# A change to a kernel

A Trainium2 kernel in raw Bass. Each change is traced through the code before it is run; then its result is given, and at the end why.

## The inputs

From the reference program:

~~~python
kernel_name = 'mk_lm_tower_d1_tok_ids256_r4_a9478b'
~~~

The reference program's inputs, by name, type and shape:

~~~text
x: int32 [128, 128]
L0_tok_emb_table: float32 [25001, 64]
L0_tok_geo_table: float32 [25001, 64]
L0_tok_visit_table: float32 [25001, 24]
L0_tok_w_item: float32 [64, 64]
L0_tok_b_item: float32 [64]
L0_tok_w_geo: float32 [64, 64]
L0_tok_b_geo: float32 [64]
L0_tok_w_visit: float32 [24, 64]
L0_tok_b_visit: float32 [64]
L0_tok_w_fuse: float32 [192, 64]
L0_tok_b_fuse: float32 [64]
L0_tok_ln_gamma: float32 [64]
L0_tok_ln_beta: float32 [64]
L0_attn_Wq: float32 [64, 64]
L0_attn_bq: float32 [64]
L0_attn_Wk: float32 [64, 64]
L0_attn_bk: float32 [64]
L0_attn_Wv: float32 [64, 64]
L0_attn_bv: float32 [64]
L0_attn_Wo: float32 [64, 64]
L0_attn_bo: float32 [64]
L0_ffn_attention_mask: float32 [8, 1, 1, 1024]
L0_ffn_wr: float32 [64, 1]
L0_ffn_br: float32 [1]
L0_ffn_w1: float32 [64, 256]
L0_ffn_b1: float32 [256]
L0_ffn_w2: float32 [256, 64]
L0_ffn_b2: float32 [64]
~~~

## The kernel

This version passes the check below. Parts that the changes do not touch are left out, as marked.

~~~python
from contextlib import ExitStack
import concourse.bass as bass
from concourse import mybir
F32 = mybir.dt.float32
F32R = mybir.dt.float32r
BF16 = mybir.dt.bfloat16
I32 = mybir.dt.int32
ALU = mybir.AluOpType
ACT = mybir.ActivationFunctionType
AX = mybir.AxisListType.X
P = 128
D = 64
VD = 24
FEAT = 2 * D + VD
HEADS = 4
HD = D // HEADS
HID = 4 * D
GB = 4
NG = P // GB
GT = GB * P
KEEP = P // 2 - 1
LN_EPS = 1e-5
SCALE = HD ** -0.5
LOWEST = -3.0e38
FIRST = 4
TAIL = P - GB * 4
PARTS = ((0, TAIL), (TAIL, P))
DVE_SUMS = ((0, 16), (16, 8), (24, 16), (40, 8), (48, 8), (56, 8), (TAIL, 8), (P - GB, GB))
POOL_SUMS = ((64, 8), (72, 8), (80, 8), (88, 8), (96, 8), (104, 8), (TAIL + 8, 4))
ACT_SCALES = (2, 5)
STORES = "DPDDPDDPPPDPDPD"
SPLIT_ROUNDS = 4
_COLS = [
# ... lines 34 to 43 left out
PACKED = _at
SPLIT = COL["w_1"][1]
def build(nc, ids, table, packed, out):
    with ExitStack() as ctx:
        def sb(name, shape, dt=F32):
            return ctx.enter_context(nc.sbuf_tensor(name, shape, dt))
        def sem(name):
            return ctx.enter_context(nc.semaphore(name))
# ... lines 52 to 69 left out
        R = sb("R", [P, P, D])
        Y = sb("Y", [P, P, D])
        W = sb("W", [P, P])
        idx = [sb(f"idx{p}", [P, GB], I32) for p in range(2)]
        G = [sb(f"G{p}", [P, GB, FEAT]) for p in range(2)]
# ... lines 75 to 97 left out
        V = [sb(f"V{p}", [P, GB, HEADS, HD + 1]) for p in range(2)]
# ... lines 99 to 119 left out
        bank = [ctx.enter_context(nc.psum_tensor(f"bank{n}", [P, 512], F32)) for n in range(8)]
# ... lines 121 to 129 left out
        S = {n: sem(n) for n in (
            "idx_ready", "gv_ready", "gt_ready", "vt_ready", "gt_out", "vt_out", "ig_ready", "vi_ready",
            "cat_ready", "catv_ready", "fu_ready", "fused_ready", "ft_ready",
            "st1_ready", "mv1_ready", "rs1_ready", "rm1_ready", "t1_ready",
            "u0_ready", "u_ready", "h1_ready", "st2_ready", "mv2_ready", "rs2_ready", "x2_ready",
            "x2h_ready", "x2s_ready", "xt_ready", "x2t_ready", "q_ready", "k_ready", "v_ready",
            "qm_ready", "qs_ready", "kh_ready", "kl_ready", "v_lo_ready", "v_out", "k_bd_in",
            "s_ready", "max_ready", "mt_ready", "max_t_ready", "max_row_in", "st_ready",
            "prob_ready", "pv_ready", "rsum_ready", "o_ready", "ot_ready", "o_t_ready", "wo_ready",
            "h2_ready", "st3_ready", "mv3_ready", "rs3_ready", "x3_ready", "x3h_ready",
            "x3s_ready", "xw_ready", "w_ready", "r_ready", "x3t_ready", "x3t_out", "f1_ready",
            "hid_ready", "f2_ready", "y_ready",
        )}
        wT_ready, topk_step, coefT_ready, cT_ready, coef_ready = (
# ... lines 144 to 148 left out
        passed = sem("passed")
        def wait(eng, name, per, g, k=None, alone=False):
            k = per if k is None else k
            if type(g) is int:
                if g < 0:
                    return
                if g >= NG:
                    g, k = NG - 1, per
            eng.wait_ge(S[name], g * per + k)
            if alone and type(g) is not int:
                eng.sem_inc(passed, 1)
        def on(g):
            return type(g) is not int or 0 <= g < NG
        def of(tile, g):
            return tile[:, bass.ds(g * GB, GB)]
        def pipeline(eng, step, ahead=2):
            turns = (NG - ahead - FIRST) // 2
            for i in range(-2, FIRST):
                step(i, i % 2, i // 2)
            with eng.Fori(0, turns) as t:
                for odd in range(2):
                    step(t * 2 + (FIRST + odd), odd, t + FIRST // 2)
            for i in range(FIRST + 2 * turns, NG + 2):
                step(i, i % 2, i // 2)
        def late(i):
            return type(i) is int and i >= NG
        def ffn_bank(d, n):
            return bank[2 - n] if late(d + 1) else bank[7 - n]
        def wo_bank(e):
            return bank[3] if late(e + 1) else bank[6]
        block = ctx.enter_context(nc.Block())
        @block.sync
        def _(sp):
# ... lines 182 to 185 left out
            def step(i, odd, half):
                b, c = i + 1, i
                if on(c):
                    wait(sp, "max_t_ready", 1, c)
                    wait(sp, "st_ready", GB, c - 1)
                    sp.dma_start(max_row[0:1, :, :].rearrange("p b (h q) -> p (b h) q", h=HEADS
                                                              ).bitcast(F32),
                                 max_t[:, :].bitcast(F32)).then_inc(S["max_row_in"], 16)
                if on(b):
                    wait(sp, "kh_ready", 1, b)
                    wait(sp, "s_ready", GB, b - 1)
                    for h in range(HEADS):
                        rows = slice(32 * h, 32 * h + 32)
                        sp.dma_start(k_bd[rows, :, h, :].bitcast(F32),
                                     k_hi[1 - odd][rows, :].rearrange("p (b k) -> p b k", b=GB
                                                                      ).bitcast(F32)
                                     ).then_inc(S["k_bd_in"], 16)
                    wait(sp, "st_ready", GB, b - 2)
                    for pair in range(2):
                        rows = slice(64 * pair, 64 * pair + 64)
                        sp.dma_start(k_pair[1 - odd][0:64, pair, :].bitcast(F32),
                                     k_hi[1 - odd][rows, :].bitcast(F32)
                                     ).then_inc(k_pair_in[1 - odd], 16)
                    wait(sp, "qs_ready", 1, b)
                    for h in range(HEADS):
                        rows = slice(32 * h, 32 * h + 32)
                        for part in range(2):
                            at = 64 * part + 32 * (h % 2)
                            sp.dma_start(q_bd[1 - odd][at:at + 32, :, h // 2, h % 2, :].bitcast(F32),
                                         q_s[rows, :].rearrange("p (b q) -> p b q", b=GB
                                                                ).bitcast(F32)
                                         ).then_inc(q_bd_in[1 - odd], 16)
                    wait(sp, "kl_ready", 1, b)
                    for pair in range(2):
                        rows = slice(64 * pair, 64 * pair + 64)
                        sp.dma_start(k_pair[1 - odd][64:P, pair, :].bitcast(F32),
                                     k_lo[1 - odd][rows, :].bitcast(F32)
                                     ).then_inc(k_pair_in[1 - odd], 16)
            pipeline(sp, step)
            def store(first, count):
                sp.dma_start(out[first:first + count, :, :].rearrange("b t d -> t b d"),
                             R[:, first:first + count, :]).then_inc(stored, 16)
# ... lines 228 to 239 left out
        def _(pool):
            def fetch(g, par):
                pool.tensor_copy(idx[par][:, :], of(idx_all, g)).then_inc(S["idx_ready"], 1)
                wait(pool, "idx_ready", 1, g, alone=True)
                wait(pool, "gt_ready", 1, g - 2, alone=True)
                wait(pool, "gv_ready", 1, g - 2, alone=True)
                wait(pool, "u_ready", 1, g - 2, alone=True)
                for b in range(GB):
                    pool.indirect_dma_start(
                        G[par][:, b, :], None, table,
                        bass.IndirectOffsetOnAxis(ap=idx[par][:, b:b + 1], axis=0),
                    ).then_inc(gathered[par], 16)
            def rstd(mv, rs, src, dst, g):
                wait(pool, src, 1, g, alone=True)
                pool.tensor_scalar(rs[:, :], mv[:, :, 1], LN_EPS, None, ALU.add
                                   ).then_inc(S[dst], 1)
                wait(pool, dst, 2, g, 1, alone=True)
                pool.tensor_tensor(rs[:, :], rs[:, :], minus_half[:, :], ALU.pow
                                   ).then_inc(S[dst], 1)
            def visit(g, par, g_half):
                pool.wait_ge(gathered[par], g_half * 64 + 64)
                wait(pool, "vt_ready", 1, g - 1, alone=True)
                pool.tensor_copy(gv[:, :, :], G[par][:, :, 2 * D:FEAT]).then_inc(S["gv_ready"], 1)
            pool.wait_ge(ids_ready, 2)
# ... lines 264 to 275 left out
            def add_routed(n):
                first, count = POOL_SUMS[n]
                part = slice(first, first + count)
                pool.tensor_tensor(Y[:, part, :], Y[:, part, :],
                                   coef[:, part].unsqueeze(2).to_broadcast([P, count, D]),
                                   ALU.mult).then_inc(pool_scaled, 1)
                pool.wait_ge(pool_scaled, n + 1)
                pool.tensor_tensor(R[:, part, :], R[:, part, :], Y[:, part, :], ALU.add
                                   ).then_inc(pool_summed, 1)
            def step(i, odd, half):
                a, d, nxt = i + 2, i - 2, i + 3
                if on(d):
                    rstd(mv3, rs3, "mv3_ready", "rs3_ready", d)
                if on(nxt):
                    fetch(nxt, 1 - odd)
                if on(d):
                    wait(pool, "x3_ready", 1, d, alone=True)
                    wait(pool, "w_ready", 1, d - 1, alone=True)
                    pool.tensor_tensor(xw[:, :, :], x3[:, :, :],
                                       w["wr"].unsqueeze(1).to_broadcast([P, GB, D]), ALU.mult
                                       ).then_inc(S["xw_ready"], 1)
                    pool.tensor_tensor(of(R, d), of(R, d), x3[:, :, :], ALU.add
                                       ).then_inc(S["r_ready"], 1)
                if on(a):
                    wait(pool, "h1_ready", 1, a - 1, alone=True)
                    pool.tensor_tensor(
                        u0[:, :, :], of(valid, a).unsqueeze(2).to_broadcast([P, GB, D]),
                        b_tenth[:, :].unsqueeze(1).to_broadcast([P, GB, D]), ALU.mult
                    ).then_inc(S["u0_ready"], 1)
                    wait(pool, "u0_ready", 1, a, alone=True)
                    pool.tensor_tensor(u[:, :, :], u0[:, :, :], G[odd][:, :, 0:D], ALU.add
                                       ).then_inc(S["u_ready"], 1)
                if on(nxt):
                    visit(nxt, 1 - odd, half + 1 + odd)
                if on(a):
                    rstd(mv1, rs1, "mv1_ready", "rs1_ready", a)
                    wait(pool, "rs1_ready", 2, a, alone=True)
                    pool.tensor_tensor(rs1[:, :], rs1[:, :], of(valid, a), ALU.mult
                                       ).then_inc(S["rm1_ready"], 1)
                if on(a):
                    rstd(mv2, rs2, "mv2_ready", "rs2_ready", a)
                if type(i) is int and i >= NG - 1:
                    pool.wait_ge(coef_ready, 1)
                    wait(pool, "y_ready", 1, TAIL // GB - 1)
                    for n in {NG - 1: (0,), NG: (1,), NG + 1: (2, 3, 4, 5)}[i]:
                        add_routed(n)
            pipeline(pool, step, ahead=3)
            pool.wait_ge(coef_ready, 2)
            wait(pool, "y_ready", 1, NG - 2)
            add_routed(len(POOL_SUMS) - 1)
        @block.scalar
        def _(act):
            def scale_routed(n):
                act.wait_ge(coef_ready, 1)
                wait(act, "y_ready", 1, TAIL // GB - 1)
                first, count = DVE_SUMS[n]
                for q in range(first, first + count):
                    last = act.activation(Y[:, q, :], Y[:, q, :], ACT.Copy, scale=coef[:, q:q + 1])
                last.then_inc(act_scaled, 1)
            act.wait_ge(consts_ready, 1)
            act.wait_ge(zeros_ready, 3)
            def attention_out(e):
                wait(act, "ot_ready", 1, e)
                wait(act, "wo_ready", 1, e - 1)
                act.activation(o_t[:, :], bank[5][:, 0:GT // 2].bitcast(BF16), ACT.Copy
                               ).then_inc(S["o_t_ready"], 1)
            def step(i, odd, half):
                a, b, c, e, d = i + 2, i + 1, i, i - 1, i - 2
                if on(a):
                    wait(act, "gt_ready", 1, a)
                    act.activation(ig_in[:, :], bank[4][:, :], ACT.Copy).then_inc(S["gt_out"], 1)
                    wait(act, "vt_ready", 1, a)
                    act.activation(vi_in[0:GB * VD, :], bank[5][0:GB * VD, 0:P], ACT.Copy
                                   ).then_inc(S["vt_out"], 1)
                    wait(act, "ig_ready", 1, a)
                    act.activation(cat[:, :], bank[6][:, :], ACT.Gelu, bias=w["b_ig"]
                                   ).then_inc(S["cat_ready"], 1)
                    wait(act, "vi_ready", 1, a)
                    act.activation(catv[:, :], bank[7][:, 0:2 * P], ACT.Gelu, bias=w["b_vi"]
                                   ).then_inc(S["catv_ready"], 1)
                if on(a):
                    wait(act, "fu_ready", 1, a)
                    wait(act, "ft_ready", 1, a - 1)
                    act.activation(fused[:, :], bank[6][:, 0:2 * P], ACT.Gelu, bias=w["b_fu"]
                                   ).then_inc(S["fused_ready"], 1)
                if on(b):
                    wait(act, "xt_ready", 1, b)
                    wait(act, "v_ready", 1, b - 1)
                    act.activation(x2t[:, :], bank[4][:, :], ACT.Copy).then_inc(S["x2t_ready"], 1)
                if on(c):
                    wait(act, "mt_ready", 1, c)
                    wait(act, "max_row_in", 16, c - 1)
                    act.activation(max_t[:, :], bank[0][0:GB * HEADS, 0:P], ACT.Copy
                                   ).then_inc(S["max_t_ready"], 1)
                if on(b):
                    wait(act, "q_ready", 1, b)
                    wait(act, "qs_ready", 1, b - 1)
                    act.activation(q_mask[:, :].bitcast(F32R), bank[4][:, :], ACT.Identity,
                                   bias=bq_lo[:, :], scale=w["lo_row"]).then_inc(S["qm_ready"], 1)
                if late(i):
                    scale_routed(ACT_SCALES[i - NG])
                if on(d):
                    wait(act, "x3t_ready", 1, d)
                    act.activation(x3t[:, :], ffn_bank(d, 0)[:, :], ACT.Copy
                                   ).then_inc(S["x3t_out"], 1)
                if on(e) and late(i):
                    attention_out(e)
                if on(b):
                    wait(act, "k_ready", 1, b)
                    if on(b - 2):
                        act.wait_ge(k_pair_in[1 - odd], (half + odd) * 64)
                    wait(act, "k_bd_in", 64, b - 2)
                    act.activation(k_hi[1 - odd][:, :], bank[3][:, :], ACT.Identity,
                                   bias=w["b_k"]).then_inc(S["kh_ready"], 1)
                if on(d):
                    wait(act, "f2_ready", 1, d - 1)
                    for m in range(2):
                        wait(act, "f1_ready", 2, d, m + 1)
                        act.activation(hid[:, m, :], ffn_bank(d, m)[:, :], ACT.Gelu_apprx_tanh,
                                       bias=w["b_1"][:, m:m + 1]).then_inc(S["hid_ready"], 1)
                for s in range(GB):
                    if on(c):
                        wait(act, "pv_ready", 1, c - 1)
                        wait(act, "st_ready", GB, c, s + 1)
                        act.activation(prob[:, s, :, :].rearrange("p h q -> p (h q)"),
                                       bank[s][:, :], ACT.Exp, scale=SCALE
                                       ).then_inc(S["prob_ready"], 1)
                    if s == 0 and on(e) and not late(i):
                        attention_out(e)
            pipeline(act, step)
        @block.vector
        def _(dve):
            dve.wait_ge(ids_in, 16)
            dve.tensor_scalar(idx_all[:, :], ids_sb[:, :], 0, 25000, ALU.max, ALU.min
                              ).then_inc(ids_ready, 1)
            dve.tensor_scalar(valid[:, :], ids_sb[:, :], 0, None, ALU.not_equal
                              ).then_inc(ids_ready, 1)
            dve.memset(ones_r[:, :].bitcast(F32), 1.0)
# ... lines 414 to 417 left out
            dve.tensor_copy(ident_bf[:, :], ident)
            dve.tensor_scalar(g_tenth[:, :], w["gamma"], 0.1, None, ALU.mult)
            dve.tensor_scalar(b_tenth[:, :], w["beta"], 0.1, None, ALU.mult)
            dve.tensor_tensor(bq_lo[:, :], w["b_q"], w["lo_row"], ALU.mult).then_inc(topk_step, 1)
            dve.wait_ge(topk_step, 1)
# ... lines 423 to 441 left out
            def stats(src, st, done, g):
                for b in range(GB):
                    last = dve.bn_stats(st[:, b, :], src(b))
                last.then_inc(S[done], 1)
            def moments(st, mv, st_done, mv_done, g):
                wait(dve, st_done, 1, g, alone=True)
                for b in range(GB):
                    last = dve.bn_aggr(mv[:, b, :], st[:, b, :])
                last.then_inc(S[mv_done], 1)
            def normalize(dst, src, mv, rs, done, g):
                for b in range(GB):
                    last = dve.tensor_scalar(dst[:, b, :], src(b), mv[:, b, 0:1], rs[:, b:b + 1],
                                             ALU.subtract, ALU.mult)
                last.then_inc(S[done], 1)
            def split_hi(dst, src, done):
                dve.tensor_copy(dst[:, :, 0, :], src[:, :, :]).then_inc(S[done], 1)
            def split_lo(dst, src, hi_done, done, g):
                wait(dve, hi_done, 1, g)
                dve.tensor_tensor(dst[:, :, 1, :], src[:, :, :], dst[:, :, 0, :].bitcast(F32),
                                  ALU.subtract).then_inc(S[done], 1)
            def kept(g):
                return lambda s: R[:, bass.ds(g * GB + s, 1), :].rearrange("p b d -> p (b d)")
            ft = bank[5][:, 0:GB * D].rearrange("p (b d) -> p b d", b=GB)
            n = [setup_steps]
            def done(ins):
                n[0] += 1
                ins.then_inc(topk_step, 1)
                dve.wait_ge(topk_step, n[0])
            def take_weights(part):
                rows = slice(0, PARTS[part][1] - PARTS[part][0])
                dve.wait_ge(wT_ready, part + 1)
                done(dve.tensor_scalar(wt_rank[rows, :], bank[4 * (1 - part)][rows, 0:P],
                                       w["br"][rows, :], None, ALU.add))
            def rounds(part, r0, r1):
                rows = slice(0, PARTS[part][1] - PARTS[part][0])
                for r in range(r0, r1):
                    src = left if r else wt_rank
                    done(dve.max(top[rows, :], src[rows, :]))
                    done(dve.match_replace(left[rows, :], top[rows, :], src[rows, :], LOWEST))
# ... lines 481 to 496 left out
            def take_coef(part):
                dve.wait_ge(cT_ready, part + 1)
                first, end = PARTS[part]
                dve.tensor_copy(coef[:, first:end], bank[4][:, 0:end - first]
                                ).then_inc(coef_ready, 1)
                dve.wait_ge(coef_ready, part + 1)
            def add_routed(n):
                first, count = DVE_SUMS[n]
                part = slice(first, first + count)
                if n in ACT_SCALES:
                    dve.wait_ge(act_scaled, ACT_SCALES.index(n) + 1)
                else:
                    dve.tensor_tensor(Y[:, part, :], Y[:, part, :],
                                      coef[:, part].unsqueeze(2).to_broadcast([P, count, D]),
                                      ALU.mult).then_inc(scaled, 1)
                    dve.wait_ge(scaled, n + 1 - sum(m < n for m in ACT_SCALES))
                dve.tensor_tensor(R[:, part, :], R[:, part, :], Y[:, part, :], ALU.add
                                  ).then_inc(summed, 1)
            def ffn_out(d):
                wait(dve, "f2_ready", 1, d)
                dve.tensor_tensor(
                    of(Y, d), ffn_bank(d, 0)[:, 0:GB * D].rearrange("p (b d) -> p b d", b=GB),
                    w["b2"].unsqueeze(1).to_broadcast([P, GB, D]), ALU.add
                ).then_inc(S["y_ready"], 1)
            def maxima(c, seqs):
                for s in seqs:
                    wait(dve, "s_ready", GB, c, s + 1)
                    dve.tensor_reduce(neg_max[:, HEADS * s:HEADS * s + HEADS],
                                      bank[s][:, :].rearrange("p (h k) -> p h k", h=HEADS),
                                      AX, ALU.max, negate=True).then_inc(S["max_ready"], 1)
            def step(i, odd, half):
                a, b, c, e, d = i + 2, i + 1, i, i - 1, i - 2
                if on(d):
                    wait(dve, "wo_ready", 1, d)
                    dve.tensor_tensor(of(R, d), of(R, d),
                                      wo_bank(d)[:, 0:GB * D].rearrange("p (b d) -> p b d", b=GB),
# ... lines 533 to 535 left out
                if on(d):
                    wait(dve, "h2_ready", 1, d, alone=True)
                    stats(kept(d), st3, "st3_ready", d)
                if on(c):
                    maxima(c, (0,))
                if on(d):
                    moments(st3, mv3, "st3_ready", "mv3_ready", d)
                if on(c):
                    maxima(c, (1,))
                if type(i) is int and i == NG - 2:
                    take_weights(0)
                if on(b):
                    wait(dve, "rs2_ready", 2, b)
                    normalize(x2, kept(b), mv2, rs2, "x2_ready", b)
                    wait(dve, "x2_ready", 1, b)
                    wait(dve, "xt_ready", 1, b - 1)
                    split_hi(x2s, x2, "x2h_ready")
                    split_lo(x2s, x2, "x2h_ready", "x2s_ready", b)
                if on(c):
                    maxima(c, (2, 3))
                if late(i):
                    add_routed(1 if i == NG else 4)
                if on(d):
                    wait(dve, "rs3_ready", 2, d)
                    wait(dve, "r_ready", 1, d - 1)
                    normalize(x3, kept(d), mv3, rs3, "x3_ready", d)
                    wait(dve, "x3_ready", 1, d)
                    wait(dve, "x3t_ready", 1, d - 1)
                    split_hi(x3s, x3, "x3h_ready")
                    split_lo(x3s, x3, "x3h_ready", "x3s_ready", d)
                if on(e):
                    pv = bank[5][:, 0:GB * HEADS * (HD + 1)].rearrange(
                        "p (b h d) -> p b h d", b=GB, h=HEADS)
                    wait(dve, "pv_ready", 1, e)
                    dve.reciprocal(rsum[:, :, :], pv[:, :, :, HD]).then_inc(S["rsum_ready"], 1)
                    wait(dve, "rsum_ready", 1, e)
                    wait(dve, "ot_ready", 1, e - 1)
                    dve.tensor_tensor(
                        o[:, :, 0:D].rearrange("p b (h d) -> p b h d", h=HEADS), pv[:, :, :, 0:HD],
                        rsum[:, :, :].unsqueeze(3).to_broadcast([P, GB, HEADS, HD]), ALU.mult
                    ).then_inc(S["o_ready"], 1)
                if on(b):
                    wait(dve, "qm_ready", 1, b)
                    if on(c):
                        dve.wait_ge(q_bd_in[odd], half * 128 + 128)
                    wait(dve, "s_ready", GB, b - 1)
                    dve.scalar_tensor_tensor(q_s[:, :], bank[4][:, :], w["b_q"], q_mask[:, :],
                                             ALU.add, ALU.subtract).then_inc(S["qs_ready"], 1)
                if on(a):
                    wait(dve, "ft_ready", 1, a, alone=True)
                    stats(lambda s: ft[:, s, :], st1, "st1_ready", a)
                if on(b):
                    wait(dve, "kh_ready", 1, b)
                    if on(b - 2):
                        dve.wait_ge(k_pair_in[1 - odd], (half + odd) * 64)
# ... lines 591 to 593 left out
                if on(a):
                    moments(st1, mv1, "st1_ready", "mv1_ready", a)
                    wait(dve, "mv1_ready", 1, a)
                    for s in range(GB):
                        last = dve.scalar_tensor_tensor(t1[:, s, :], ft[:, s, :], mv1[:, s, 0:1],
                                                        g_tenth[:, :], ALU.subtract, ALU.mult)
                    last.then_inc(S["t1_ready"], 1)
                if on(b):
                    wait(dve, "v_ready", 1, b)
                    wait(dve, "pv_ready", 1, b - 2)
                    v_new = V[1 - odd][:, :, :, 0:HD]
                    v_ps = bank[4][:, :].rearrange("p (b k h d) -> p b k h d", b=GB, k=2, h=HEADS)
                    dve.tensor_tensor(
                        v_new, v_ps[:, :, 1],
                        w["bv"].rearrange("p (h d) -> p h d", h=HEADS).unsqueeze(1).to_broadcast(
                            [P, GB, HEADS, HD]), ALU.add).then_inc(S["v_lo_ready"], 1)
                if on(d):
                    wait(dve, "xw_ready", 1, d)
                    dve.tensor_reduce(of(W, d), xw[:, :, :], AX, ALU.add
                                      ).then_inc(S["w_ready"], 1)
                if on(b):
                    wait(dve, "v_lo_ready", 1, b)
                    dve.tensor_tensor(v_new, v_new, v_ps[:, :, 0], ALU.add
                                      ).then_inc(S["v_out"], 1)
                if on(a):
                    wait(dve, "t1_ready", 1, a)
                    wait(dve, "u_ready", 1, a)
                    wait(dve, "rm1_ready", 1, a)
                    for s in range(GB):
                        last = dve.scalar_tensor_tensor(kept(a)(s), t1[:, s, :], rs1[:, s:s + 1],
                                                        u[:, s, :], ALU.mult, ALU.add)
                    last.then_inc(S["h1_ready"], 1)
                if on(a):
                    wait(dve, "h1_ready", 1, a, alone=True)
                    stats(kept(a), st2, "st2_ready", a)
                if type(i) is int and i == NG - 2:
                    rounds(0, 0, SPLIT_ROUNDS)
                if type(i) is int and i == NG - 1:
                    rounds(0, SPLIT_ROUNDS, KEEP // 8)
                    select(0)
                if type(i) is int and i == NG - 1:
                    take_coef(0)
                    wait(dve, "r_ready", 1, TAIL // GB - 1)
                    add_routed(0)
                if on(d) and not late(i):
                    ffn_out(d)
                if type(i) is int and i == NG:
                    add_routed(2)
                    add_routed(3)
# ... lines 643 to 648 left out
            take_coef(1)
            wait(dve, "r_ready", 1, NG - 1)
            add_routed(6)
            ffn_out(NG - 1)
            wait(dve, "y_ready", 1, NG - 1)
            add_routed(7)
        @block.tensor
        def _(pe):
            pe.wait_ge(consts_ready, 1)
            pe.wait_ge(zeros_ready, 3)
            mm = nc.tensor.matmul
            def attention_t(e):
                wait(pe, "o_ready", 1, e)
                wait(pe, "t1_ready", 1, e + 3)
                for s in range(GB):
                    last = mm(bank[5][:, s * P // 2:(s + 1) * P // 2].bitcast(BF16),
                              o[:, s, :], ident_bf[:, :], start=True, stop=True,
                              is_transpose=True)
                last.then_inc(S["ot_ready"], 1)
            def project(e):
                wait(pe, "o_t_ready", 1, e)
                if late(e + 1):
                    wait(pe, "prob_ready", GB, e)
                else:
                    wait(pe, "hid_ready", 2, e - 1)
                for s in range(GB):
                    for n in range(3):
                        last = mm(wo_bank(e)[:, s * D:(s + 1) * D],
                                  o_t[0:D + 1, s * P:(s + 1) * P], wo_part[0:D + 1, n, :],
                                  start=(n == 0), stop=(n == 2))
                last.then_inc(S["wo_ready"], 1)
            def ffn_second(d):
                wait(pe, "hid_ready", 2, d)
                for s in range(GB):
                    for m in range(2):
                        last = mm(ffn_bank(d, 0)[:, s * D:(s + 1) * D],
                                  hid[:, m, s * P:(s + 1) * P], w["w_2"][:, m * D:(m + 1) * D], start=(m == 0), stop=(m == 1))
                last.then_inc(S["f2_ready"], 1)
            def weights_t(part):
                first, end = PARTS[part]
                wait(pe, "w_ready", 1, end // GB - 1)
                wait(pe, "v_out", 1, NG - 2 + part)
                mm(bank[4 * (1 - part)][0:end - first, 0:P], W[:, first:end], ident,
                   start=True, stop=True, is_transpose=True).then_inc(wT_ready, 1)
            def coefficients(part):
                rows = slice(0, PARTS[part][1] - PARTS[part][0])
                pe.wait_ge(coefT_ready, part + 1)
                mm(bank[4][:, rows], coef_t[rows, :], ident[rows, rows],
                   start=True, stop=True, is_transpose=True).then_inc(cT_ready, 1)
            def values(e, odd, seqs):
                for s in seqs:
                    for h in range(HEADS):
                        at = (s * HEADS + h) * (HD + 1)
                        last = mm(bank[5][:, at:at + HD + 1], prob[:, s, h, :],
                                  V[1 - odd][:, s, h, :], start=True, stop=True)
                return last
            def scores_t(c, odd, seqs):
                for s in seqs:
                    tok = slice(s * P, (s + 1) * P)
                    mm(bank[s][:, :], ones_r[:, :], max_row[:, s, :], start=True, stop=False)
                    for pair in range(2):
                        last = mm(bank[s][:, pair * 2 * P:(pair + 1) * 2 * P],
                                  k_pair[odd][:, pair, tok],
                                  q_bd[odd][:, s, pair, :, :].rearrange("p h q -> p (h q)"),
                                  start=False, stop=(pair == 1))
                    last.then_inc(S["st_ready"], 1)
            def step(i, odd, half):
                a, b, c, e, d = i + 2, i + 1, i, i - 1, i - 2
                if type(i) is int and i == NG - 2:
                    weights_t(0)
                if type(i) is int and i == NG + 1:
                    weights_t(1)
                if on(a):
                    pe.wait_ge(gathered[odd], (half + 1) * 64 + 64)
                    wait(pe, "v_out", 1, a - 2)
                    for s in range(GB):
                        last = mm(bank[4][:, s * P:(s + 1) * P], G[odd][:, s, 0:2 * D], ident,
                                  start=True, stop=True, is_transpose=True)
                    last.then_inc(S["gt_ready"], 1)
                if on(a):
                    wait(pe, "gv_ready", 1, a)
                    wait(pe, "t1_ready", 1, a - 1)
                    wait(pe, "o_t_ready", 1, a - 4)
                    mm(bank[5][0:GB * VD, 0:P], gv[:, :, :].rearrange("p b d -> p (b d)"), ident,
                       start=True, stop=True, is_transpose=True).then_inc(S["vt_ready"], 1)
                if on(c):
                    wait(pe, "k_bd_in", 64, c)
                    wait(pe, "qs_ready", 1, c)
                    for s in range(GB):
                        wait(pe, "prob_ready", GB, c - 1, s + 1)
                        mm(bank[s][:, :], q_s[:, s * P:(s + 1) * P],
                           k_bd[:, s, :, :].rearrange("p h k -> p (h k)"), start=True, stop=True
                           ).then_inc(S["s_ready"], 1)
                if on(a):
                    wait(pe, "gt_out", 1, a)
                    wait(pe, "h2_ready", 1, a - 4)
                    mm(bank[6][:, :], w["w_ig"], ig_in[:, :], start=True, stop=True
                       ).then_inc(S["ig_ready"], 1)
                if on(e):
                    wait(pe, "prob_ready", GB, e)
                    wait(pe, "v_out", 1, e)
                    wait(pe, "vt_out", 1, e + 3)
                    values(e, odd, (0,))
                if on(a):
                    wait(pe, "vt_out", 1, a)
                    wait(pe, "y_ready", 1, a - 5)
                    for n in range(2):
                        last = mm(bank[7][:, n * P:(n + 1) * P],
                                  w["w_vi"][0:GB * VD, n * P:(n + 1) * P], vi_in[0:GB * VD, :],
                                  start=True, stop=True)
                    last.then_inc(S["vi_ready"], 1)
                if on(e):
                    values(e, odd, (1,))
                if on(a):
                    wait(pe, "catv_ready", 1, a)
                    mm(bank[6][:, 0:2 * P], w["w_fv"], catv[:, :], start=True, stop=False)
                    for n, wf in enumerate(("w_fe", "w_fo")):
                        last = mm(bank[6][:, 0:2 * P], w[wf],
                                  cat[:, :].rearrange("p (r s q) -> p s r q", r=2, s=2)[:, n],
                                  start=False, stop=(n == 1))
                    last.then_inc(S["fu_ready"], 1)
                if on(b):
                    wait(pe, "x2s_ready", 1, b)
                    wait(pe, "gt_out", 1, b + 1)
                    for s in range(GB):
                        last = mm(bank[4][:, s * P:(s + 1) * P],
                                  x2s[:, s, :, :].rearrange("p k d -> p (k d)").bitcast(F32),
                                  ident, start=True, stop=True, is_transpose=True)
                    last.then_inc(S["xt_ready"], 1)
                if on(e):
                    values(e, odd, (2,))
                if on(c):
                    wait(pe, "max_ready", GB, c)
                    mm(bank[0][:, 0:P], neg_max[:, :], ident, start=True, stop=True,
                       is_transpose=True).then_inc(S["mt_ready"], 1)
                if on(b):
                    wait(pe, "x2t_ready", 1, b)
                    mm(bank[4][:, :], hi["w_q"], x2t[:, :], start=True, stop=False)
                    mm(bank[4][:, :], lo["w_q"], x2t[:, :], start=False, stop=True
                       ).then_inc(S["q_ready"], 1)
                if on(e):
                    values(e, odd, (3,)).then_inc(S["pv_ready"], 1)
                if on(d):
                    wait(pe, "x3s_ready", 1, d)
                    wait(pe, "catv_ready", 1, d + 4)
                    for s in range(GB):
                        last = mm(ffn_bank(d, 0)[:, s * P:(s + 1) * P],
                                  x3s[:, s, :, :].rearrange("p k d -> p (k d)").bitcast(F32),
                                  ident, start=True, stop=True, is_transpose=True)
                    last.then_inc(S["x3t_ready"], 1)
                if on(b):
                    wait(pe, "max_ready", GB, b - 1)
                    mm(bank[3][:, :], hi["w_k"], x2t[:, :], start=True, stop=False)
                    mm(bank[3][:, :], lo["w_k"], x2t[:, :], start=False, stop=True
                       ).then_inc(S["k_ready"], 1)
                if on(e) and late(i):
                    attention_t(e)
                    project(e)
                if type(i) is int and i == NG + 1:
                    ffn_second(NG - 2)
                if on(a):
                    wait(pe, "fused_ready", 1, a)
                    wait(pe, "o_ready", 1, a - 3)
                    for n in range(2):
                        last = mm(bank[5][:, n * P:(n + 1) * P], fused[:, n * P:(n + 1) * P],
                                  ident, start=True, stop=True, is_transpose=True)
                    last.then_inc(S["ft_ready"], 1)
                if on(d):
                    wait(pe, "x3t_out", 1, d)
                    wait(pe, "fused_ready", 1, d + 4)
                    for m in range(2):
                        cols = slice(m * P, (m + 1) * P)
                        mm(ffn_bank(d, m)[:, :], hi["w_1"][:, cols], x3t[:, :],
                           start=True, stop=False)
                        mm(ffn_bank(d, m)[:, :], lo["w_1"][:, cols], x3t[:, :],
                           start=False, stop=True
                           ).then_inc(S["f1_ready"], 1)
                if on(c):
                    wait(pe, "max_row_in", 16, c)
                    pe.wait_ge(q_bd_in[odd], half * 128 + 128)
                    pe.wait_ge(k_pair_in[odd], half * 64 + 64)
                    scores_t(c, odd, (0,))
                if on(b):
                    wait(pe, "qs_ready", 1, b)
                    for s in range(GB):
                        last = mm(bank[4][:, s * P:(s + 1) * P], x2t[:, s * P:(s + 1) * P],
                                  v_parts[:, :, :].rearrange("p k d -> p (k d)"),
                                  start=True, stop=True)
                    last.then_inc(S["v_ready"], 1)
                if on(c):
                    scores_t(c, odd, (1, 2))
                    if type(c) is int and c == NG - 1:
                        coefficients(0)
                    wait(pe, "kl_ready", 1, c + 1)
# ... lines 843 to 852 left out
def kernel(x, L0_tok_emb_table, L0_tok_geo_table, L0_tok_visit_table, L0_tok_w_item,
# ... lines 854 to 862 left out
    def per_head(wt):
        wt = wt.reshape(wt.shape[0], HEADS, 1, HD)
        return np.broadcast_to(wt, (wt.shape[0], HEADS, 2, HD)).reshape(wt.shape[0], P)
# ... lines 866 to 897 left out
    args = [nc.dram_tensor(n, a.shape, mybir.dt.from_np(a.dtype), kind="ExternalInput").ap()
            for n, a in arrays.items()]
    out = nc.dram_tensor("out", (P, P, D), F32, kind="ExternalOutput").ap()
# ... lines 901 to 904 left out
~~~

## The check

Each version is built for the chip and then run in the instruction-level simulator with its race detector on. The run must end, and the outputs must be finite and agree with the reference within bounds. A version can fail by a data race, a semaphore race, a deadlock, NaN or inf, wrong values, a read of memory that it has not written, or a refusal by the build. The simulator fills memory that was never written with NaN and refuses most reads of bytes that still belong to an earlier tile. The race detector takes semaphore waits and drains, with what follows from them, as order. Queue order serves between TensorE's matmuls and transposes, except in the row-tile case below; on another engine it does not order a compute instruction's write after an earlier compute instruction's read, whatever the distance. It also counts as data races, when nothing orders them, two engines on one PSUM bank and 32-partition quadrant, reads included; two matmuls from different row tiles of one tiling mode into one bank and quadrant; and two Pool instructions in which different Q7 cores both read or both write the same 16 partitions, the cores being counted from each operand's start partition. A wait on an engine's compute instruction covers its earlier compute instructions. Most reads of SBUF or PSUM bytes last written under another tensor's name are refused, padding included.

## Change 1, to the kernel above

~~~diff
--- before.py
+++ after.py
@@ -157,6 +157,9 @@
             eng.wait_ge(S[name], g * per + k)
             if alone and type(g) is not int:
                 eng.sem_inc(passed, 1)
+        def ends(eng, name, per, g, k=None, alone=False):
+            if type(g) is int:
+                wait(eng, name, per, g, k, alone)
         def on(g):
             return type(g) is not int or 0 <= g < NG
         def of(tile, g):
@@ -336,7 +339,7 @@
             act.wait_ge(zeros_ready, 3)
             def attention_out(e):
                 wait(act, "ot_ready", 1, e)
-                wait(act, "wo_ready", 1, e - 1)
+                ends(act, "wo_ready", 1, e - 1)
                 act.activation(o_t[:, :], bank[5][:, 0:GT // 2].bitcast(BF16), ACT.Copy
                                ).then_inc(S["o_t_ready"], 1)
             def step(i, odd, half):
@@ -355,21 +358,21 @@
                                    ).then_inc(S["catv_ready"], 1)
                 if on(a):
                     wait(act, "fu_ready", 1, a)
-                    wait(act, "ft_ready", 1, a - 1)
+                    ends(act, "ft_ready", 1, a - 1)
                     act.activation(fused[:, :], bank[6][:, 0:2 * P], ACT.Gelu, bias=w["b_fu"]
                                    ).then_inc(S["fused_ready"], 1)
                 if on(b):
                     wait(act, "xt_ready", 1, b)
-                    wait(act, "v_ready", 1, b - 1)
+                    ends(act, "v_ready", 1, b - 1)
                     act.activation(x2t[:, :], bank[4][:, :], ACT.Copy).then_inc(S["x2t_ready"], 1)
                 if on(c):
                     wait(act, "mt_ready", 1, c)
-                    wait(act, "max_row_in", 16, c - 1)
+                    ends(act, "max_row_in", 16, c - 1)
                     act.activation(max_t[:, :], bank[0][0:GB * HEADS, 0:P], ACT.Copy
                                    ).then_inc(S["max_t_ready"], 1)
                 if on(b):
                     wait(act, "q_ready", 1, b)
-                    wait(act, "qs_ready", 1, b - 1)
+                    ends(act, "qs_ready", 1, b - 1)
                     act.activation(q_mask[:, :].bitcast(F32R), bank[4][:, :], ACT.Identity,
                                    bias=bq_lo[:, :], scale=w["lo_row"]).then_inc(S["qm_ready"], 1)
                 if late(i):
@@ -384,18 +387,18 @@
                     wait(act, "k_ready", 1, b)
                     if on(b - 2):
                         act.wait_ge(k_pair_in[1 - odd], (half + odd) * 64)
-                    wait(act, "k_bd_in", 64, b - 2)
+                    ends(act, "k_bd_in", 64, b - 2)
                     act.activation(k_hi[1 - odd][:, :], bank[3][:, :], ACT.Identity,
                                    bias=w["b_k"]).then_inc(S["kh_ready"], 1)
                 if on(d):
-                    wait(act, "f2_ready", 1, d - 1)
+                    ends(act, "f2_ready", 1, d - 1)
                     for m in range(2):
                         wait(act, "f1_ready", 2, d, m + 1)
                         act.activation(hid[:, m, :], ffn_bank(d, m)[:, :], ACT.Gelu_apprx_tanh,
                                        bias=w["b_1"][:, m:m + 1]).then_inc(S["hid_ready"], 1)
                 for s in range(GB):
                     if on(c):
-                        wait(act, "pv_ready", 1, c - 1)
+                        ends(act, "pv_ready", 1, c - 1)
                         wait(act, "st_ready", GB, c, s + 1)
                         act.activation(prob[:, s, :, :].rearrange("p h q -> p (h q)"),
                                        bank[s][:, :], ACT.Exp, scale=SCALE
@@ -548,7 +551,7 @@
                     wait(dve, "rs2_ready", 2, b)
                     normalize(x2, kept(b), mv2, rs2, "x2_ready", b)
                     wait(dve, "x2_ready", 1, b)
-                    wait(dve, "xt_ready", 1, b - 1)
+                    ends(dve, "xt_ready", 1, b - 1)
                     split_hi(x2s, x2, "x2h_ready")
                     split_lo(x2s, x2, "x2h_ready", "x2s_ready", b)
                 if on(c):
@@ -557,10 +560,10 @@
                     add_routed(1 if i == NG else 4)
                 if on(d):
                     wait(dve, "rs3_ready", 2, d)
-                    wait(dve, "r_ready", 1, d - 1)
+                    ends(dve, "r_ready", 1, d - 1)
                     normalize(x3, kept(d), mv3, rs3, "x3_ready", d)
                     wait(dve, "x3_ready", 1, d)
-                    wait(dve, "x3t_ready", 1, d - 1)
+                    ends(dve, "x3t_ready", 1, d - 1)
                     split_hi(x3s, x3, "x3h_ready")
                     split_lo(x3s, x3, "x3h_ready", "x3s_ready", d)
                 if on(e):
@@ -569,7 +572,7 @@
                     wait(dve, "pv_ready", 1, e)
                     dve.reciprocal(rsum[:, :, :], pv[:, :, :, HD]).then_inc(S["rsum_ready"], 1)
                     wait(dve, "rsum_ready", 1, e)
-                    wait(dve, "ot_ready", 1, e - 1)
+                    ends(dve, "ot_ready", 1, e - 1)
                     dve.tensor_tensor(
                         o[:, :, 0:D].rearrange("p b (h d) -> p b h d", h=HEADS), pv[:, :, :, 0:HD],
                         rsum[:, :, :].unsqueeze(3).to_broadcast([P, GB, HEADS, HD]), ALU.mult
@@ -578,7 +581,7 @@
                     wait(dve, "qm_ready", 1, b)
                     if on(c):
                         dve.wait_ge(q_bd_in[odd], half * 128 + 128)
-                    wait(dve, "s_ready", GB, b - 1)
+                    ends(dve, "s_ready", GB, b - 1)
                     dve.scalar_tensor_tensor(q_s[:, :], bank[4][:, :], w["b_q"], q_mask[:, :],
                                              ALU.add, ALU.subtract).then_inc(S["qs_ready"], 1)
                 if on(a):
@@ -600,7 +603,7 @@
                     last.then_inc(S["t1_ready"], 1)
                 if on(b):
                     wait(dve, "v_ready", 1, b)
-                    wait(dve, "pv_ready", 1, b - 2)
+                    ends(dve, "pv_ready", 1, b - 2)
                     v_new = V[1 - odd][:, :, :, 0:HD]
                     v_ps = bank[4][:, :].rearrange("p (b k h d) -> p b k h d", b=GB, k=2, h=HEADS)
                     dve.tensor_tensor(
@@ -616,8 +619,8 @@
                     dve.tensor_tensor(v_new, v_new, v_ps[:, :, 0], ALU.add
                                       ).then_inc(S["v_out"], 1)
                 if on(a):
-                    wait(dve, "t1_ready", 1, a)
-                    wait(dve, "u_ready", 1, a)
+                    ends(dve, "t1_ready", 1, a)
+                    ends(dve, "u_ready", 1, a)
                     wait(dve, "rm1_ready", 1, a)
                     for s in range(GB):
                         last = dve.scalar_tensor_tensor(kept(a)(s), t1[:, s, :], rs1[:, s:s + 1],
@@ -658,7 +661,7 @@
             pe.wait_ge(zeros_ready, 3)
             mm = nc.tensor.matmul
             def attention_t(e):
-                wait(pe, "o_ready", 1, e)
+                ends(pe, "o_ready", 1, e)
                 wait(pe, "t1_ready", 1, e + 3)
                 for s in range(GB):
                     last = mm(bank[5][:, s * P // 2:(s + 1) * P // 2].bitcast(BF16),
@@ -668,9 +671,9 @@
             def project(e):
                 wait(pe, "o_t_ready", 1, e)
                 if late(e + 1):
-                    wait(pe, "prob_ready", GB, e)
+                    ends(pe, "prob_ready", GB, e)
                 else:
-                    wait(pe, "hid_ready", 2, e - 1)
+                    ends(pe, "hid_ready", 2, e - 1)
                 for s in range(GB):
                     for n in range(3):
                         last = mm(wo_bank(e)[:, s * D:(s + 1) * D],
@@ -727,13 +730,13 @@
                     last.then_inc(S["gt_ready"], 1)
                 if on(a):
                     wait(pe, "gv_ready", 1, a)
-                    wait(pe, "t1_ready", 1, a - 1)
+                    ends(pe, "t1_ready", 1, a - 1)
                     wait(pe, "o_t_ready", 1, a - 4)
                     mm(bank[5][0:GB * VD, 0:P], gv[:, :, :].rearrange("p b d -> p (b d)"), ident,
                        start=True, stop=True, is_transpose=True).then_inc(S["vt_ready"], 1)
                 if on(c):
                     wait(pe, "k_bd_in", 64, c)
-                    wait(pe, "qs_ready", 1, c)
+                    ends(pe, "qs_ready", 1, c)
                     for s in range(GB):
                         wait(pe, "prob_ready", GB, c - 1, s + 1)
                         mm(bank[s][:, :], q_s[:, s * P:(s + 1) * P],
@@ -745,13 +748,13 @@
                     mm(bank[6][:, :], w["w_ig"], ig_in[:, :], start=True, stop=True
                        ).then_inc(S["ig_ready"], 1)
                 if on(e):
-                    wait(pe, "prob_ready", GB, e)
-                    wait(pe, "v_out", 1, e)
+                    ends(pe, "prob_ready", GB, e)
+                    ends(pe, "v_out", 1, e)
                     wait(pe, "vt_out", 1, e + 3)
                     values(e, odd, (0,))
                 if on(a):
                     wait(pe, "vt_out", 1, a)
-                    wait(pe, "y_ready", 1, a - 5)
+                    ends(pe, "y_ready", 1, a - 5)
                     for n in range(2):
                         last = mm(bank[7][:, n * P:(n + 1) * P],
                                   w["w_vi"][0:GB * VD, n * P:(n + 1) * P], vi_in[0:GB * VD, :],
@@ -769,7 +772,7 @@
                     last.then_inc(S["fu_ready"], 1)
                 if on(b):
                     wait(pe, "x2s_ready", 1, b)
-                    wait(pe, "gt_out", 1, b + 1)
+                    ends(pe, "gt_out", 1, b + 1)
                     for s in range(GB):
                         last = mm(bank[4][:, s * P:(s + 1) * P],
                                   x2s[:, s, :, :].rearrange("p k d -> p (k d)").bitcast(F32),
@@ -790,14 +793,14 @@
                     values(e, odd, (3,)).then_inc(S["pv_ready"], 1)
                 if on(d):
                     wait(pe, "x3s_ready", 1, d)
-                    wait(pe, "catv_ready", 1, d + 4)
+                    ends(pe, "catv_ready", 1, d + 4)
                     for s in range(GB):
                         last = mm(ffn_bank(d, 0)[:, s * P:(s + 1) * P],
                                   x3s[:, s, :, :].rearrange("p k d -> p (k d)").bitcast(F32),
                                   ident, start=True, stop=True, is_transpose=True)
                     last.then_inc(S["x3t_ready"], 1)
                 if on(b):
-                    wait(pe, "max_ready", GB, b - 1)
+                    ends(pe, "max_ready", GB, b - 1)
                     mm(bank[3][:, :], hi["w_k"], x2t[:, :], start=True, stop=False)
                     mm(bank[3][:, :], lo["w_k"], x2t[:, :], start=False, stop=True
                        ).then_inc(S["k_ready"], 1)
@@ -815,7 +818,7 @@
                     last.then_inc(S["ft_ready"], 1)
                 if on(d):
                     wait(pe, "x3t_out", 1, d)
-                    wait(pe, "fused_ready", 1, d + 4)
+                    ends(pe, "fused_ready", 1, d + 4)
                     for m in range(2):
                         cols = slice(m * P, (m + 1) * P)
                         mm(ffn_bank(d, m)[:, :], hi["w_1"][:, cols], x3t[:, :],
~~~

### Trace

**Step 1. Hunks in order.**
- A helper `ends` calls `wait` only when `type(g) is int`. Inside `Fori` the group is an expression, so each call there emits nothing. Prologue and epilogue steps keep their waits.
- ScalarE: `wo_ready` (o_t), `ft_ready` (fused), `v_ready` (x2t), `max_row_in` (max_t), `qs_ready` (q_mask), `k_bd_in` (k_hi), `f2_ready` (hid), `pv_ready` (prob).
- VectorE: `xt_ready` (x2s), `r_ready` (x3), `x3t_ready` (x3s), `ot_ready` (o), `s_ready` (q_s), `pv_ready` (V), `t1_ready` and `u_ready` (t1, u).
- TensorE: `o_ready`, `prob_ready`/`hid_ready` in `project` (bank 3/bank 6), `t1_ready` (bank 5), `qs_ready` (q_s), `prob_ready` and `v_out` in values, `y_ready` (bank 7), `gt_out` (bank 4), `catv_ready` (bank 7), `max_ready` (bank 3), `fused_ready` (bank 6).

No increment, operand, shape or bank changes. Partly left out: kernel, select and the tail of TensorE's step, with the ordinary calls of `attention_t`, `project`, `ffn_second`.

**Step 2. Loop values.** NG = 32. TensorE, ScalarE, VectorE and SP run `turns` = 13, so i = 4..29 is in the loop. Pool uses ahead=3 and has 12 turns, i = 4..27. First trip i=4: a=6, b=5, c=4, e=3, d=2. Middle i=16: a=18, b=17, c=16, e=15, d=14. Last i=29: a=31, b=30, c=29, e=28, d=27. All groups are on. Each dropped wait needs a kept one implying it, also at i=4, where the preceding step 3 is an int step with its waits intact.

**Step 3. ScalarE rewriting what TensorE read.** Can fused(6) overwrite before ft(5) has read it? The kept `fu_ready` 6 is incremented by a matmul queued after step 3's ft(5), and a wait on an engine's compute instruction covers its earlier compute instructions.

**Step 4. o_t and hid.** Does o_t(3) follow project(2)? At the top of its step VectorE waits `wo_ready` for d = 2 = e-1, and later in that step writes t1(6). The kept `wait(pe, "t1_ready", 1, e + 3)` in `attention_t` is for 6, and ScalarE waits `ot_ready` 3. The chain holds without the hidden tail.

Does hid(2) follow ffn_second(1)? VectorE's `ffn_out(1)` in step 3 waits `f2_ready` 1, and h2(2) follows it on the same queue. TensorE's kept `wait(pe, "h2_ready", 1, a - 4)` is 2 and stands before f1(2), which ScalarE awaits through `f1_ready`. The `h2_ready` increment falls in the lines left out after the R addition, but VectorE itself waits for it afterwards, before `stats`. Order is established.

**Step 5. ScalarE buffers read by DMA or VectorE.** max_t(4) against the SP DMA reading max_t(3): TensorE waited `max_row_in` 16·3+16 = 64 in step 3 before `scores_t`. `mt_ready` 4 comes later on that queue. The Trainium skill's DMA page says only the full increment proves that the data landed; this is the full count.

k_hi(5) against the k_bd DMAs of group 3: TensorE's kept `wait(pe, "k_bd_in", 64, c)` reaches 64·4+64 = 320, all DMAs through group 4, before k(5) increments `k_ready`. The other readers of that k_hi slot stay behind the retained `k_pair_in` wait.

q_mask(5) against VectorE's read for group 4: TensorE waited `qs_ready` for b=4 before v(4), and q(5) is later. All three close.

**Step 6. VectorE's dropped waits.**
- x2s(5): VectorE waited `v_ready` 4 in step 3, and v(4) is queued after xt(4).
- x3(2): xw(1) alone would not cover Pool's R addition that follows it. However, `rs3_ready` 2·2+2 = 6 is incremented by Pool's `rstd` at the start of step 4, after the addition of step 3. That covers it.
- x3s(2): `f2_ready` 1, awaited by `ffn_out(1)`, depends on hid(1), f1(1) and x3t(1), so x3t(1) has finished.
- o(3): `wo_ready` 2 at the step top. project(2) waits `o_t_ready` 2, produced after ScalarE waits `ot_ready` 2.
- q_s(5): `maxima` awaited all four `s_ready` of c=4 earlier in the step. The `q_bd_in` wait for the DMA readers remains.
- V for group 5: `pv_ready` for e=3 was awaited in the same step, exactly b-2.

**Step 7. The VectorE read of its own t1.** Queue order alone is not accepted here; the Trainium skill's VectorE page says its pipeline drain does not make a same-engine read-after-write safe. After t1(6) comes the V addition incrementing `v_lo_ready`, and `wait(dve, "v_lo_ready", 1, b)` stands before the read of t1. That wait covers the earlier t1 writes. For u(6), Pool increments `u_ready` before `rm1_ready` 6, which is still awaited.

**Step 8. TensorE data reads.** o(3) in `attention_t`: kept `t1_ready` 6, and VectorE writes o(3) before t1(6) in that step. q_s(4): `qs_ready` 4 was awaited in step 3 before v(4). prob(3): the score loop awaits `prob_ready` for c-1=3 at s+1 = 1..4, all before `values`. V(3): `v_out` a-2 = 4 exceeds the needed 3. Nothing open.

**Step 9. TensorE bank overwrites.**
- Bank 6, project(3) after ScalarE's hid(2) read: in the loop, ScalarE runs `hid` before the s loop, and `attention_out` after s=0. `o_t_ready` 3 therefore covers it. The `prob_ready` branch is reached only with an int.
- Bank 5, vt(6) after VectorE's t1(5) read: `o_t_ready` a-4 = 2 leads back to `attention_t(2)`, which waited `t1_ready` 5.
- Bank 7, vi(6) after `ffn_out(1)`: `v_out` 4 is too early, since that instruction precedes `ffn_out` in step 3. `h2_ready` 2, awaited before ig(6), is from VectorE's step 4 and follows `ffn_out(1)`.
- Bank 4, xt(5): `gt_out` 6 was awaited before ig.
- Bank 7, x3t(2): `catv_ready` 6 was awaited before fu.
- Bank 3, k(5): `max_ready` for c=4 was awaited before mt.
- Bank 6, f1(2): `fused_ready` 6 was awaited before ft.

**Step 10. Edges and semaphores.** At i=29 the indices shift uniformly; i=30 on uses ints and waits as before. Fewer waits add no deadlock. Could DMA increments overlap now? SP still waits `st_ready` c-1 before the next max_row DMA and `s_ready` b-1 before the next k_bd set, and both imply TensorE met the earlier full count.

**Step 11. Weighing.** Every dropped wait has a kept path. The riskiest is vi into bank 7 without `y_ready`, closed by `wait(pe, "h2_ready", 1, a - 4)`; next is t1, closed by the `v_lo_ready` wait. The forecast is a pass, with small doubt from the lines left out.

Verdict before the run: it passes the check (chance of passing: 92 in 100).

### Result

The version passed the check.

## Why change 1 passed

A near version failed with a data race:

~~~text
PsumBankConflict: PSUM bank conflict (core 0): PE WRITE(bank5) and the earlier Activation READ(bank5) both use PSUM bank 5, partitions 0-31, and nothing orders them: the earlier instruction is Activation instruction #76 and engine PE is only synchronized with Activation instructions through #75.
Prior Instruction I-1082 : ACT Activation wait:S[vt_ready]>=R[Activation_tmp_1077] out=[dt.float32@vi_in_set:[[128, 96], [1, 128]]] in=[dt.float32@bank5_set:[[512, 96], [1, 128]], 0, 1, 0] func=ActivationFunctionType.Copy  update:S[vt_out]++1
[cut]
~~~

From that version to this one:

~~~diff
--- before.py
+++ after.py
@@ -751,5 +751,5 @@
                     ends(pe, "prob_ready", GB, e)
                     ends(pe, "v_out", 1, e)
-                    ends(pe, "vt_out", 1, e + 3)
+                    wait(pe, "vt_out", 1, e + 3)
                     values(e, odd, (0,))
                 if on(a):
~~~

The tightest place is bank 5 in TensorE's step. The transposed `gv` is written there and ScalarE copies it out with `act.activation(vi_in[0:GB * VD, :], bank[5][0:GB * VD, 0:P], ACT.Copy`. `values(e, odd, (0,))` then writes the same bank, ahead of `wait(pe, "vt_out", 1, a)`. The earlier `wait(pe, "gt_out", 1, a)` covers only the preceding ScalarE copy.

What orders the pair is `wait(pe, "vt_out", 1, e + 3)`, and e + 3 is a. This version keeps it as `wait` while the two lines above it become `ends`. The near version made it `ends`, which emits nothing for an expression group. Its message names a PE write and an Activation read of bank5, with PE synchronized only through #75 and the read at #76. The read updates `vt_out`. The write is cut from the message; it is likely `values` for sequence 0, the next bank 5 write on that queue.

The rule is in the check: two engines on one PSUM bank and quadrant need an order. The PSUM page gives it for the chip too.

The dropped lines beside it are implied. The score loop already awaits `prob_ready` for c - 1, which is e. The `v_out` wait at a - 2 is past e. `y_ready` for a - 5 follows from `wait(pe, "h2_ready", 1, a - 4)`.

The trace in hindsight. The forecast was right. Steps 3 to 9 decided it by finding, for each dropped wait, a kept wait that implies it. The recount agrees: 13 turns give i = 4 to 29, Pool's 12 give 4 to 27, `max_row_in` reaches 64, `k_bd_in` 320 and `rs3_ready` 6.

Step 9 treats bank 5 only for `vt` after VectorE's read for t1. It does not say why `vt_out` had to stay a `wait` before `values`, which is where the near version broke; since this change leaves that line alone, no dropped wait was missed.

Step 4 rested on the left-out `h2_ready` increment; its `o_t` chain uses only waits that are printed, though the ordinary calls of `attention_t` and `project` are in the left-out tail. The pass settles in the simulator that these doubts did no harm; the chip was not run.

To carry over. When waits are dropped from a loop as implied, find for each one a kept wait that covers the last access of the same buffer or PSUM bank. A wait on the same engine's preceding instruction, as `gt_out` is for the `vt_out` copy, does not cover the next.
